# A change to a kernel

A Trainium2 kernel in raw Bass. Each change is traced through the code before it is run; then its result is given, and at the end why.

## The inputs

From the reference program:

~~~python
kernel_name = 'mk_adj_resnorm_d4_adj_r2_0249e4'
~~~

The reference program's inputs, by name, type and shape:

~~~text
x: float32 [8, 1024, 128]
adj: float32 [1024, 1024]
L0_gnn_weight: float32 [128, 128]
L0_gnn_bias: float32 [128]
L1_gnn_q: float32 [128, 128]
L1_gnn_k: float32 [128, 128]
L1_gnn_v: float32 [128, 128]
L2_gnn_g_w: float32 [257]
L2_gnn_g_b: float32 []
L2_gnn_weight: float32 [128, 128]
L2_gnn_bias: float32 [128]
L3_gnn_weight: float32 [3, 1, 128, 128]
L3_gnn_bias: float32 [1, 1, 128]
~~~

## The kernel

This version passes the check below. Parts that the changes do not touch are left out, as marked.

~~~python
import concourse.bass as bass
from concourse import mybir
from contextlib import ExitStack
import numpy as np
F32 = mybir.dt.float32
F16 = mybir.dt.float16
U32 = mybir.dt.uint32
ALU = mybir.AluOpType
ACT = mybir.ActivationFunctionType
AX = mybir.AxisListType
B, N, D = 8, 1024, 128
P = 128
C = N // P
# ... lines 14 to 18 left out
X_UP = 16.0
SUM_UP = 4096.0
SJ_UP = 1024.0
W_DOWN = 1.0 / 32
# ... lines 23 to 25 left out
LO_UP = 2048.0
# ... lines 27 to 31 left out
LN_ARG = (4, 4, 5, 4)
LN_LINKS = (5, 5, 6, 5)
DVE_COPIES = 1
END_PARTS = ((0, 6), (6, 8))
END = 4
L2_LINKS = 4
# ... lines 38 to 43 stand in the diff
    def __init__(self, eng, sem, b, per):
        self.eng, self.sem, self.base, self.per, self.n = eng, sem, b * per, per, 0
    def mark(self, ins):
# ... lines 47 to 57 left out
        self.x3, self.xq, self.gr, self.pq, self.u, self.outb, self.acc = x3, xq, gr, pq, u, outb, acc
def adj_resnorm(nc, x, adj, adj_t, w_first, w2, w3, rows, out):
    ctx = ExitStack()
    with ctx:
# ... lines 62 to 68 left out
        a_hi = sb("a_hi", [P, C, N], F16)
        a_lo = sb("a_lo", [P, C, N], F16)
# ... lines 71 to 87 left out
        x0 = sb("x0", [P, C, D])
        xmax, xpow, xinv, c_y0 = (sb(n_, [P, 1]) for n_ in ("xmax", "xpow", "xinv", "c_y0"))
        x0s = sb("x0s", [P, 2, C, D], F16)
# ... lines 91 to 95 left out
        vhis = (sb("vhi", [P, C, AVW], F16), sb("vhib", [P, C, AVW], F16))
        vhss = (sb("vhs", [P, C, AVW], F16), sb("vhsb", [P, C, AVW], F16))
        vlos = (sb("vlo", [P, C, D], F16), sb("vlob", [P, C, D], F16))
        att = sb("att", [P, RING, N])
        p_hi, p_lo = sb("p_hi", [P, RING, N], F16), sb("p_lo", [P, RING, N], F16)
        xas = (sb("xa", [P, C, D]), sb("xb1", [P, C, D]))
        qT, kT, w0_sb, v_sb, m_sb = (xas[1][:, j] for j in range(5))
        x2s = sb("x2s", [P, 2, C, D], F16)
# ... lines 104 to 112 left out
        xq = sb("xq", [P, 2, N], F16)
# ... lines 114 to 116 left out
        stats = sb("stats", [P, 5, C, 2, 3])
        pair = sb("pair", [P, C, 2])
        minus_half = sb("minus_half", [P, C])
# ... lines 120 to 125 stand in the diff
        row_bufs.append(x2s[:].rearrange("p a c d -> p (a c d)").bitcast(F32))
        r0 = ps("r0", [P, N])
        r1 = ps("r1", [P, N])
# ... lines 129 to 134 stand in the diff
        z_end = Stage(cd(att[:, 0]), x1T, p_hi[:, 0:2], cd(att[:, 1]), cd(att[:, 2]), cd(att[:, 3]), r1)
        names = ("w_in bc_in wq_in iu_ok x_in x1_in ident_ok const_ok m_cp w3_c m_mm w_max w_sum w_red w_ok wj_c "
                 "dg_mm dg_hi dg_lo adj_hi adj_lo adj_up deg_ok sc_ok b3_ok "
                 "norm_sq norm_r dis_ok x_a x_b x_h x_max x_sum x_st x_hi x_lo "
                 "y0_mm y0_hi y0_lo p0_mm e0_c e0 x1t_mm x1t_hi x1t_lo g_mm g_hi g_lo v_mm v_hi v_s v_lo "
                 "s_mm th ex pm ph pl av_mm e1a e1a_c x2_hi sj_c e1b "
                 "sj_l xx_mm xb_c xb_ok y2_mm y2_hi y2_lo rr_mm p2_mm l2_c x3t_mm x3t_hi x3t_lo "
                 "r_mm r_hi r_lo p_mm p_cp u_mm u_ok t_mm q_ok q_hi q_lo o_mm fa f_c stored").split()
        names += [f"ln{k_}{end}" for k_ in range(4) for end in ("", "_r", "_v", "_a")]
        S = {n_: sem(n_) for n_ in names}
# ... lines 145 to 147 left out
        def half(h):
            return slice(h * HALF, (h + 1) * HALF)
        def chunk(c):
            return slice(c * P, (c + 1) * P)
        def half_chunks(h):
            return slice(h * C // 2, (h + 1) * C // 2)
        def is_first(i, n):
            return isinstance(i, int) and i == n
# ... lines 156 to 164 left out
        def _(sp):
            for h in range(2):
                sp.dma_start(x0[:, half_chunks(h)], x[0][:, half_chunks(h)]).then_inc(S[("x_a", "x_b")[h]], 16)
            for c in range(C):
                sp.dma_start(adjT[:, c, :], adj_t[chunk(c)]).then_inc(adj_in[c], 16)
# ... lines 170 to 173 left out
            for c in range(C):
# ... lines 175 to 179 left out
                sp.dma_start(row_bufs[c % len(row_bufs)], adj[chunk(c)]).then_inc(row_in[c], 16)
            out_v = out.rearrange("b (c p) d -> b p c d", p=P)
            sp.wait_ge(S["e0"], 1)
            sp.dma_start(x0[:], x[2]).then_inc(S["x_in"], 16)
            for i in range(2, B):
                if i < B - 1:
                    sp.wait_ge(S["e0"], i + 1)
                    sp.dma_start(x0[:], x[i + 1]).then_inc(S["x_in"], 16)
# ... lines 188 to 191 left out
            for h, (first, end) in enumerate(END_PARTS):
                sp.wait_ge(S["ln3_v"], h + 1)
                sp.wait_ge(S["ln3_a"], B + h)
                sp.dma_start(out_v[B - 1][:, first:end], z_end.outb[:, first:end]).then_inc(S["stored"], 16)
            sp.wait_ge(S["stored"], 16 * (B + 1))
        @block.gpsimd
        def _(pool):
# ... lines 199 to 206 left out
            def norm_root(k_, b):
                pool.wait_ge(S[f"ln{k_}"], LN_LINKS[k_] * b + LN_ARG[k_])
# ... lines 209 to 219 left out
            for i in range(1, B - 1):
                norm_root(2, i - 1)
                if i >= 2:
                    norm_root(3, i - 2)
                norm_root(1, i)
# ... lines 225 to 231 stand in the diff
            norm_root(3, B - 3)
            norm_root(3, B - 2)
            for h, part in enumerate(END_PARTS):
                hc = slice(*part)
                pool.wait_ge(S["ln3"], LN_LINKS[3] * (B - 1) + LN_ARG[3] * (h + 1))
                nc.gpsimd.tensor_tensor(small[:, END, ROOT, hc], small[:, END, ARG, hc], minus_half[:, hc],
                                        ALU.pow).then_inc(S["ln3_r"], 1)
        @block.scalar
        def _(act):
            def copy(dst, src, scale=1.0, **more):
                return nc.scalar.activation(dst, src, ACT.Copy, scale=scale, **more)
            def x0_hi(b):
                act.wait_ge(S["x_st"], 5 * (b + 1))
                copy(x0s[:, 0], x0_of(b)[:], xinv[:]).then_inc(S["x_hi"], 1)
            def first_x0_hi(h):
                act.wait_ge(S["x_st"], 5)
                copy(x0s[:, 0, half_chunks(h)], x0[:, half_chunks(h)], xinv[:]).then_inc(S["x_hi"], 1)
            for c in range(C):
                act.wait_ge(adj_in[c], 16)
                if c < C - 1:
                    copy(a_hi[:, c], adjT[:, c], ADJ_UP).then_inc(S["adj_hi"], 1)
                else:
                    for h in range(2):
                        copy(a_hi[:, c, half(h)], adjT[:, c, half(h)], ADJ_UP).then_inc(S["adj_hi"], 1)
# ... lines 256 to 258 left out
                if c == 1:
                    act.wait_ge(S["m_mm"], 1)
                    copy(m_sb, m7[:, 2 * P:3 * P]).then_inc(S["m_cp"], 1)
            def scale_adj(first, last_):
                for c in range(first, last_):
                    act.wait_ge(S["adj_lo"], c + 1 if c < C - 1 else C + 1)
                    copy(adjT[:, c], adjT[:, c], LO_UP * P_UP).then_inc(S["adj_up"], 1)
            def degrees(first, last_):
                for c in range(first, last_):
                    act.wait_ge(row_in[c], 16)
                    copy(junk[:, c * N:(c + 1) * N] if c < C - 1 else last_junk, row_bufs[c % len(row_bufs)], accum_out=deg[:, c:c + 1]).then_inc(S["deg_ok"], 1)
# ... lines 270 to 275 left out
            def norm(k_, b, t, first, end=C):
                act.wait_ge(S[f"ln{k_}"], LN_LINKS[k_] * (b + 1))
# ... lines 278 to 282 left out
            def copy_x2(b):
# ... lines 284 to 287 left out
                copy(x2s[:, 0], xas[b % 2][:], X_UP).then_inc(S["x2_hi"], 1)
            def y2_hi(b, h):
                act.wait_ge(S["y2_mm"], 2 * b + h + 1)
                copy(yT[:, 0, half(h)], y2_src(b, h), Y2_DOWN).then_inc(S["y2_hi"], 1)
            def x3t_hi(z, b, h):
                act.wait_ge(S["x3t_mm"], 2 * b + h + 1)
                copy(z.xq[:, 0, half(h)], z.acc[:, half(h)], X_UP).then_inc(S["x3t_hi"], 1)
# ... lines 295 to 299 left out
            def p_copy(z, b):
                act.wait_ge(S["p_mm"], b + 1)
                copy(z.pq[:], cd(z.acc[:]), R_DOWN * Q_DOWN).then_inc(S["p_cp"], 1)
# ... lines 303 to 309 left out
            def y0_hi(b, h, src):
                act.wait_ge(S["y0_mm"], 2 * b + h + 1)
                copy(yT[:, 0, half(h)], src, Y0_DOWN).then_inc(S["y0_hi"], 1)
            def x1t_hi(b, src):
                for h in range(2):
                    act.wait_ge(S["x1t_mm"], 2 * b + h + 1)
                    copy(xts[b % 2][:, 0, half(h)], src[:, half(h)], X_UP).then_inc(S["x1t_hi"], 1)
            def g_hi(b, src):
                for h in range(2):
                    act.wait_ge(S["g_mm"], 2 * b + h + 1)
                    copy(gs[b % 2][:, 0, half(h)], src[:, half(h)], W_DOWN).then_inc(S["g_hi"], 1)
            def v_hi(b, src):
                for h in range(2):
                    act.wait_ge(S["v_mm"], 2 * b + h + 1)
                    copy(vhis[b % 2][:, half_chunks(h), 0:D], cd(src[:])[:, half_chunks(h)], W_DOWN).then_inc(S["v_hi"], 1)
            def v_whole(b, src):
# ... lines 326 to 331 stand in the diff
            def exponent(i, t):
                t8, s = i * C, t % RING
                act.wait_ge(S["s_mm"], t8 + t + 1)
                if RING <= t8 + t < FULL * C + RING:
# ... lines 336 to 342 stand in the diff
            def p_hi_part(i, t):
                t8, s = i * C, t % RING
                act.wait_ge(S["pm"], t8 + t + 1)
                act.wait_ge(S["av_mm"], max(t8 + t - RING + 1, FULL * C))
                copy(p_hi[:, s], att[:, s], 1.0 / LO_UP).then_inc(S["ph"], 1)
# ... lines 348 to 352 left out
            def start():
                scale_adj(0, 3)
                y0_hi(0, 0, r1[:, half(0)])
                y0_hi(0, 1, r1[:, half(1)])
                degrees(0, 3)
                x0_hi(1)
                for h in range(2):
                    act.wait_ge(S["dg_mm"], h + 1)
                    copy(d_hi[:, half(h)], r0[:, half(h)], 1.0 / ADJ_UP).then_inc(S["dg_hi"], 1)
                scale_adj(3, C)
                degrees(3, 6)
                act.wait_ge(S["p0_mm"], 2)
                y0_hi(1, 0, m7[:])
                norm(0, 0, xas[0], V_CHUNKS)
                x1t_hi(0, r1)
                degrees(6, 7)
                g_hi(0, r2)
                y0_hi(1, 1, av[:, 2])
                v_whole(0, r1)
                for t in range(C):
                    exponent(0, t)
                    if t == 5:
                        degrees(7, 8)
                    if t == 6:
                        norm(0, 1, xas[1], V_CHUNKS)
                x1t_hi(1, r0)
                g_hi(1, r1)
                v_whole(1, r0)
                for t in range(C):
                    exponent(1, t)
                    if t == 3:
                        norm(1, 0, xas[0], V_CHUNKS)
                        copy_x2(0)
                act.wait_ge(S["p0_mm"], 4)
                y2_hi(0, 0)
                x0_hi(2)
# ... lines 389 to 400 stand in the diff
                    act.wait_ge(S["y0_mm"], 2 * (i + 1))
                    x0_hi(i + 1)
                y2_hi(i - 1, 1)
                if not last:
                    bias_rows()
                act.wait_ge(S["p2_mm"], i)
                y0_hi(i + 1, 0, r1[:, half(0)])
                norm(2, i - 1, x3, V_CHUNKS)
                if last:
                    norm(3, i - 2, outb, 0, C // 2)
                    act.wait_ge(S["o_mm"], 2 * (i - 1))
                for h in range(2):
                    x3t_hi(z_all, i - 1, h)
                y0_hi(i + 1, 1, r1[:, half(1)])
                r_hi(z_all, i - 1, 0)
                if last:
                    act.wait_ge(S["q_lo"], 2 * (i - 1))
                p_copy(z_all, i - 1)
                r_hi(z_all, i - 1, 1)
                for h in range(2):
                    row_squares(i + 1, h)
                norm(1, i, xas[i % 2], V_CHUNKS)
                q_hi(z_all, i - 1, 0)
                if last:
                    norm(3, i - 2, outb, C // 2)
                copy_x2(i)
                q_hi(z_all, i - 1, 1)
                norm(0, i + 1, xas[(i + 1) % 2], V_CHUNKS)
# ... lines 429 to 435 stand in the diff
                front(i)
                back(i)
# ... lines 438 to 444 stand in the diff
                l_.then_inc(S["ln1_a"], 1)
# ... lines 446 to 456 stand in the diff
            act.wait_ge(S["p2_mm"], B - 1)
            for h in range(2):
                y2_hi(B - 1, h)
            act.wait_ge(S["o_mm"], 2 * (B - 2))
# ... lines 461 to 478 left out
            for h, (first, end) in enumerate(END_PARTS):
                act.wait_ge(S["ln3"], LN_LINKS[3] * (B - 1) + 2 * LN_ARG[3] + 1 + h)
# ... lines 481 to 485 left out
        def _(dve):
            tt = nc.vector.tensor_tensor
            ts = nc.vector.tensor_scalar
            stt = nc.vector.scalar_tensor_tensor
# ... lines 490 to 497 left out
            def ln_arg(k_, b, cs=slice(0, C), at=None, before=0):
                ch = Count(dve, S[f"ln{k_}"], b, LN_ARG[k_])
                ch.base, ch.n = LN_LINKS[k_] * b + before, 1
                ch.wait()
                at = k_ if at is None else at
                st, sm = stats[:, at, cs], small[:, at, :, cs]
                me, mo = st[:, :, 0, 1], st[:, :, 1, 1]
                tt(sm[:, 0], me, mo, ALU.subtract)
                ch.mark(stt(sm[:, 2], st[:, :, 0, 2], 0.0 if k_ == 3 else D * EPS, st[:, :, 1, 2], ALU.add, ALU.add))
                stt(sm[:, 4], me, -1.0, mo, ALU.mult, ALU.subtract)
                ch.wait()
                if k_ == 3:
                    stt(sm[:, 1], sm[:, 0], 0.25, sm[:, 0], ALU.mult, ALU.mult)
                    ch.link(stt(sm[:, 3], sm[:, 2], 1.0 / D, eps_deg[:, cs], ALU.mult, ALU.add))
                    ch.mark(tt(sm[:, ARG], sm[:, 3], sm[:, 1], ALU.add))
                else:
                    ch.link(stt(sm[:, 1], sm[:, 0], 0.25, sm[:, 0], ALU.mult, ALU.mult))
                    if k_ == 2:
                        ch.link(stt(sm[:, 3], sm[:, 2], 1.0 / D, sm[:, 1], ALU.mult, ALU.add))
                        ch.mark(tt(sm[:, ARG], sm[:, 3], dis2[:, cs], ALU.mult))
                    else:
                        ch.mark(stt(sm[:, ARG], sm[:, 2], 1.0 / D, sm[:, 1], ALU.mult, ALU.add))
                ch.end()
# ... lines 521 to 567 left out
            def first_x0_lo(h):
                hc = half_chunks(h)
# ... lines 570 to 656 left out
            def split_lo(dst, src, scale, hi, name, count):
                dve.wait_ge(S[name + "_hi"], count)
                stt(dst, src, scale, hi, ALU.mult, ALU.subtract).then_inc(S[name + "_lo"], 1)
            def y2_lo(b, h):
                split_lo(yT[:, 1, half(h)], y2_src(b, h), Y2_DOWN, yT[:, 0, half(h)], "y2", 2 * b + h + 1)
            def sums_read(b, src):
                dve.wait_ge(S["xx_mm"], b + 1)
                nc.vector.tensor_copy(xs[:, 0:3], src[:, 0:3]).then_inc(S["xb_c"], 1)
# ... lines 665 to 672 left out
            def l2_read(ch, b, src):
                dve.wait_ge(S["rr_mm"], b + 1)
                nc.vector.tensor_copy(tmp[:, 0], src[:, 0:P])
                ch.mark(tt(r2b[:], src[:, P:2 * P], b2_bc[:], ALU.add))
# ... lines 677 to 696 left out
            def u_part(z, b):
# ... lines 698 to 700 left out
                stt(z.u[:], cd(r2), c_u, b3_rows[:], ALU.mult, ALU.add).then_inc(S["u_ok"], 1)
            def q_part(z, b, h):
                hc = half_chunks(h)
# ... lines 704 to 713 left out
            def end_sum(b, h):
                hc = half_chunks(h)
                dve.wait_ge(S["o_mm"], 2 * b + h + 1)
                stt(u[:, hc], cd(r0[:])[:, hc], c_o, u[:, hc], ALU.mult, ALU.add).then_inc(S["fa"], 1)
            def row_sums(b):
                ch = Count(dve, S["e1a_c"], b, 2)
                dve.wait_ge(S["av_mm"], C * (b + 1))
# ... lines 721 to 726 left out
            def attention_residual(b, j):
                o = (j % 3) * AVW
                xa = xas[b % 2]
                return stt(xa[:, j], av[:, j // 3, o:o + D], rinv[:, j:j + 1], xa[:, j], ALU.mult, ALU.add)
            def sj_low():
                return tt(one_sj[:, :, 2], sj[:], one_sj[:, :, 1], ALU.subtract)
            def sj_step(ch, b, step, low=True):
                if step == 0:
                    dve.wait_ge(S["ln1_a"], b + 1 + is_first(b, B - 1))
                    dve.wait_ge(S["ln1_v"], b + 1 + is_first(b, B - 1))
                    ch.link(tt(tmp[:], xas[b % 2][:], row(wj_bc[:]), ALU.mult))
                if step == 1:
                    ch.link(nc.vector.tensor_reduce(sj[:], tmp[:], AX.X, ALU.add))
                    nc.vector.tensor_copy(one_sj[:, :, 1], sj[:])
                if step == 2:
                    ch.link(tt(tmp[:], xas[b % 2][:], row(wi_bc[:]), ALU.mult))
                    if low:
                        sj_low()
                if step == 3:
                    ch.link(nc.vector.tensor_reduce(sig[:], tmp[:], AX.X, ALU.add))
                    ch.link(ts(sig[:], sig[:], wr_gb[:, 1:2], None, ALU.add))
                    ch.end()
            def x2_lo(b):
                dve.wait_ge(S["x2_hi"], b + 1)
                stt(x2s[:, 1], xas[b % 2][:], X_UP, x2s[:, 0], ALU.mult, ALU.subtract).then_inc(S["e1b"], 1)
            def mask(i, t):
                t8, s = i * C, t % RING
                dve.wait_ge(S["ex"], t8 + t + 1)
                tt(att[:, s], att[:, s], adjT[:, t, :], ALU.mult).then_inc(S["pm"], 1)
            def p_lo_part(i, t):
                t8, s = i * C, t % RING
                dve.wait_ge(S["ph"], t8 + t + 1 - FULL * C)
                stt(p_lo[:, s], p_hi[:, s], -LO_UP, att[:, s], ALU.mult, ALU.add).then_inc(S["pl"], 1)
            def y0_lo(b, h, src):
                split_lo(yT[:, 1, half(h)], src, Y0_DOWN, yT[:, 0, half(h)], "y0", 2 * b + h + 1)
            def x1t_lo(b, src):
                for h in range(2):
                    split_lo(xts[b % 2][:, 1, half(h)], src[:, half(h)], X_UP, xts[b % 2][:, 0, half(h)], "x1t", 2 * b + h + 1)
            def g_lo(b, src):
                for h in range(2):
                    split_lo(gs[b % 2][:, 1, half(h)], src[:, half(h)], W_DOWN, gs[b % 2][:, 0, half(h)], "g", 2 * b + h + 1)
# ... lines 768 to 774 stand in the diff
                    self.ch = Count(dve, S["e0_c"], 0, row_links(b + 1) - row_links(b))
                    self.ch.base = row_links(b)
                    self.scale = small[:, 4, 2, 0:1]
                def begin(self):
                    self.ch.link(ts(self.scale, c_y0[:], c_w0, None, ALU.mult))
                def y_half(self, h, src):
                    hc = half_chunks(h)
# ... lines 782 to 809 left out
            def start():
# ... lines 811 to 872 left out
                l_.then_inc(S["e1a"], 1)
                mask(1, 1)
                dve.wait_ge(S["e1a"], 1)
# ... lines 876 to 884 left out
                sj_ch = Count(dve, S["sj_c"], 0, 5)
# ... lines 886 to 891 left out
                sj_low().then_inc(S["sj_l"], 1)
                mask(1, 7)
                l2_ch = Count(dve, S["l2_c"], 0, L2_LINKS)
# ... lines 895 to 900 left out
                l2_read(l2_ch, 0, r0)
                l2_rank_one(l2_ch, z_all, 0)
                y2_lo(0, 1)
                return l2_ch
            def relu_residual(i):
                dve.wait_ge(S["fa"], 2 * (i - 1))
# ... lines 907 to 926 stand in the diff
                    if t == 3:
# ... lines 928 to 934 stand in the diff
            def back(i, l2_ch):
                last = i >= 2
                xa, xn = xas[i % 2], xas[(i + 1) % 2]
                sj_ch = Count(dve, S["sj_c"], i, 5)
                if last:
                    y2_lo(i - 1, 1)
# ... lines 941 to 957 left out
                l_.then_inc(S["e1a"], 1)
# ... lines 959 to 963 left out
                dve.wait_ge(S["e1a"], i + 1)
# ... lines 965 to 982 left out
                q_lo(z_all, i - 1, 1)
                for k_ in range(2):
# ... lines 985 to 1042 stand in the diff
            sums(B - 1)
            for h in range(2):
                x3t_lo(z_all, B - 2, h)
            sj_step(sj_ch, B - 1, 2, False)
            sj_step(sj_ch, B - 1, 3)
            for h in range(2):
# ... lines 1049 to 1055 stand in the diff
            ln_begin(2, B - 1, z_end.x3)
            u_part(z_all, B - 2)
            q_part(z_all, B - 2, 0)
# ... lines 1059 to 1076 left out
            dve.wait_ge(S["fa"], 2 * (B - 1))
            dve.wait_ge(S["stored"], 16 * (B - 2))
            stt(outb[:], u[:], 0.0, x3[:], ALU.max, ALU.add).then_inc(S["f_c"], 1)
# ... lines 1080 to 1083 left out
            def end_part(h, first, end):
                hc = slice(first, end)
                dve.wait_ge(S["o_mm"], 2 * B - 1 + h)
                stt(z.u[:, hc], cd((r1[:], r2)[h])[:, hc], c_o, z.u[:, hc], ALU.mult, ALU.add).then_inc(S["fa"], 1)
                dve.wait_ge(S["fa"], 2 * B - 1 + h)
                stt(z.outb[:, hc], z.u[:, hc], 0.0, z.x3[:, hc], ALU.max, ALU.add).then_inc(S["f_c"], 1)
                dve.wait_ge(S["f_c"], B + h)
                chunk_stats(END, z.outb, range(first, end)).then_inc(S["ln3"], 1)
# ... lines 1092 to 1107 left out
        def _(pe):
            mm = nc.tensor.matmul
# ... lines 1110 to 1116 left out
            mm(m7[:, 4:5], ones[:], xmax[:], start=True, stop=True).then_inc(S["x_sum"], 1)
            keep_busy(2)
            pe.wait_ge(S["wq_in"], 16)
            pe.wait_ge(S["x_st"], 1)
            mm(m7[:, 2 * P:3 * P], qT, kT, start=True, stop=True).then_inc(S["m_mm"], 1)
            pe.wait_ge(S["ident_ok"], 3)
            keep_busy(11)
            def split_product(dst, s_hi, s_lo, m_hi, m_lo, start, stop):
                mm(dst, s_hi, m_hi, start=start, stop=False, skip_group_check=True)
                mm(dst, s_hi, m_lo, start=False, stop=False, skip_group_check=True)
                return mm(dst, s_lo, m_hi, start=False, stop=stop, skip_group_check=True)
# ... lines 1128 to 1144 left out
            def laplacian_part(dst, src, h, first, end):
                for j in range(h * C // 2, (h + 1) * C // 2):
                    for m in range(first, end):
                        l_ = split_product(dst[:, chunk(j)], a_hi[:, m, chunk(j)], a_lo[:, m, chunk(j)],
                                           src[:, 0, chunk(m)], src[:, 1, chunk(m)], m == 0 and j == h * C // 2, m == C - 1)
                return l_
# ... lines 1151 to 1173 left out
            def loop_blocks():
                for h in range(2):
                    for m in range(h * C // 2, (h + 1) * C // 2):
                        dst = r0[:, chunk(m)]
                        mm(dst, ident_up[:], a_hi[:, m, chunk(m)], start=True, stop=False, skip_group_check=True)
                        mm(dst, ident_up[:], a_lo[:, m, chunk(m)], start=False, stop=False, skip_group_check=True)
# ... lines 1180 to 1195 stand in the diff
                            skip_group_check=True)
                l_.then_inc(S["xx_mm"], 1)
            def sums_w2(dst, b):
                pe.wait_ge(S["xb_ok"], b + 1)
                mm(dst[:, 0:P], xb[:, 0], w2_sb[:], start=True, stop=True)
                mm(dst[:, P:2 * P], xb[:, 1], w2_sb[:], start=True, stop=True).then_inc(S["rr_mm"], 1)
            def weights_sum(part, first, end):
                pe.wait_ge(S["w_max"], end)
                mm(m7[:, 3 * P:3 * P + end - first], ones[:], wmax[:, first:end], start=True, stop=True).then_inc(S["w_sum"], 1)
            for c in range(C):
                if c == 3:
                    weights_sum(0, 0, 3)
                if c in (0, C // 2):
                    pe.wait_ge(S["x_lo"], 1 + 2 * c // C)
# ... lines 1210 to 1222 left out
            def row_max_sum(b):
                pe.wait_ge(S["x_max"], b + 1)
                mm(m7[:, 4:5], ones[:], xmax[:], start=True, stop=True).then_inc(S["x_sum"], 1)
# ... lines 1226 to 1230 left out
            def g_product(b, dst):
                xt = xts[b % 2]
                for h in range(2):
                    pe.wait_ge(S["x1t_lo"], 2 * b + h + 1)
                    split_product(dst[:, half(h)], ms[:, 0], ms[:, 1], xt[:, 0, half(h)], xt[:, 1, half(h)],
                                  True, True).then_inc(S["g_mm"], 1)
            def v_product(b, dst):
                for h in range(2):
# ... lines 1239 to 1245 stand in the diff
                l_.then_inc(S["s_mm"], 1)
            def next_scores(i, t):
                pe.wait_ge(S["th"], i * C + t - 1)
# ... lines 1249 to 1260 stand in the diff
                vhi, vlo, vhs = vhis[i % 2], vlos[i % 2], vhss[i % 2]
                pe.wait_ge(S["pl"], (i - FULL) * C + t + 1)
                for j in range(C):
                    o = (j % 3) * AVW
                    acc = av[:, j // 3, o:o + D + 1]
                    mm(acc, p_hi[:, s, chunk(j)], vhi[:, t, 0:D + 1], start=(t == 0 and j % 3 == 0), stop=False,
                       skip_group_check=True)
                    mm(acc[:, 0:D], p_hi[:, s, chunk(j)], vlo[:, t, :], start=False, stop=False, skip_group_check=True)
                    l_ = mm(acc, p_lo[:, s, chunk(j)], vhs[:, t, 0:D + 1], start=False, stop=(t == C - 1),
                            skip_group_check=True)
                l_.then_inc(S["av_mm"], 1)
            def start():
# ... lines 1273 to 1278 left out
                pe.wait_ge(S["x_lo"], 3)
# ... lines 1280 to 1287 left out
                pe.wait_ge(S["g_lo"], 2)
# ... lines 1289 to 1293 left out
                pe.wait_ge(S["v_hi"], 2)
# ... lines 1295 to 1302 left out
                pe.wait_ge(S["th"], C - 1)
                x1_t(1, r0)
                attend(0, 5)
                pe.wait_ge(S["th"], C)
                g_product(1, r1)
                v_product(1, r0)
                pe.wait_ge(S["g_lo"], 4)
# ... lines 1310 to 1312 left out
                pe.wait_ge(S["v_hi"], 4)
# ... lines 1314 to 1317 left out
                pe.wait_ge(S["e1a"], 1)
# ... lines 1319 to 1324 left out
                pe.wait_ge(S["x_st"], 11)
                pe.wait_ge(S["e1b"], 1)
# ... lines 1327 to 1334 left out
                pe.wait_ge(S["th"], 2 * C)
                pe.wait_ge(S["sj_l"], 1)
                sum_x2(r0)
                adj_x2_part(0, 4, r0)
                adj_x2_part(0, 5, r0)
                attend(1, 6)
                sums_w2(r0, 0)
# ... lines 1342 to 1366 stand in the diff
                adj_x2(1)
                pe.wait_ge(S["e1a"], i)
                attend(i, 0)
                next_scores(i, 4)
                attend(i, 1)
# ... lines 1372 to 1398 stand in the diff
                    pe.wait_ge(S["x_lo"], i + 3)
                    adj_x0(0, 0, ahead)
                pe.wait_ge(S["y2_lo"], 2 * i)
                pe.wait_ge(S["th"], (i + 1) * C)
                project(r0, yT, w2s[:, 0], w2s[:, 1]).then_inc(S["p2_mm"], 1)
                pe.wait_ge(S["x_lo"], i + 3)
# ... lines 1405 to 1408 left out
                transpose_half(r0, x3, 0).then_inc(S["x3t_mm"], 1)
                pe.wait_ge(S["ln2_a"], i)
                transpose_half(r0, x3, 1).then_inc(S["x3t_mm"], 1)
                adj_x0(1, C - 3)
                pe.wait_ge(S["e1a"], i + 1)
                for h in range(2):
                    pe.wait_ge(S["x3t_lo"], 2 * (i - 1) + h + 1)
                    project_half(r2, xq, w3s[:, 0, 0], w3s[:, 0, 1], h).then_inc(S["r_mm"], 1)
                project(r0, xq, w3s[:, 1, 0], w3s[:, 1, 1]).then_inc(S["p_mm"], 1)
# ... lines 1418 to 1423 left out
                project_half(r2, xq, w3s[:, 2, 0], w3s[:, 2, 1], 1).then_inc(S["u_mm"], 1)
                laplacian_part(r0, rs, 0, C // 2, C).then_inc(S["t_mm"], 1)
                apply_laplacian(r0, rs, C // 2, C).then_inc(S["t_mm"], 1)
                pe.wait_ge(S["q_lo"], 2 * i - 1)
                laplacian_part(r0, xq, 0, 0, C // 2)
                pe.wait_ge(S["q_ok"], 2 * i)
                laplacian_part(r0, xq, 1, 0, C // 2)
                x1_t(i + 1, r1)
                pe.wait_ge(S["q_lo"], 2 * i)
                laplacian_part(r0, xq, 0, C // 2, C).then_inc(S["o_mm"], 1)
# ... lines 1434 to 1440 stand in the diff
                                       src[:, 0, chunk(m)], src[:, 1, chunk(m)], m == 0, m == C - 1)
                return l_
            def x3_t(z, b):
# ... lines 1444 to 1447 left out
            def r_product(z, b):
                for h in range(2):
                    pe.wait_ge(S["x3t_lo"], 2 * b + h + 1)
                    project_half(r2, z.xq, w3s[:, 0, 0], w3s[:, 0, 1], h).then_inc(S["r_mm"], 1)
            def p_product(z):
                project(z.acc, z.xq, w3s[:, 1, 0], w3s[:, 1, 1]).then_inc(S["p_mm"], 1)
            def u_product(z, b):
                pe.wait_ge(S["r_lo"], 2 * b + 1)
                project_half(r2, z.xq, w3s[:, 2, 0], w3s[:, 2, 1], 0)
                pe.wait_ge(S["r_lo"], 2 * b + 2)
                project_half(r2, z.xq, w3s[:, 2, 0], w3s[:, 2, 1], 1).then_inc(S["u_mm"], 1)
            start()
            back(1)
# ... lines 1461 to 1476 stand in the diff
            sums_w2(av[:, 2], B - 1)
            pe.wait_ge(S["e1a"], B + 1)
            r_product(z_all, B - 2)
# ... lines 1480 to 1482 left out
            apply_laplacian(r0, rs, 0, C // 2).then_inc(S["t_mm"], 1)
# ... lines 1484 to 1489 left out
            last_chunk(r0, rs, C // 2, C).then_inc(S["t_mm"], 1)
# ... lines 1491 to 1495 left out
            for h in range(2):
                apply_laplacian(r0, xq, h * C // 2, (h + 1) * C // 2).then_inc(S["o_mm"], 1)
            pe.wait_ge(S["q_lo"], 2 * B)
            for h, (first, end) in enumerate(END_PARTS):
                if h == 1:
                    pe.wait_ge(S["u_ok"], B)
                apply_laplacian((r1, r2)[h], z_end.xq, first, end).then_inc(S["o_mm"], 1)
# ... lines 1503 to 1529 left out
~~~

## The check

Each version is built for the chip and then run in the instruction-level simulator with its race detector on. The run must end, and the outputs must be finite and agree with the reference within bounds. A version can fail by a data race, a semaphore race, a deadlock, NaN or inf, wrong values, a read of memory that it has not written, or a refusal by the build. The simulator fills memory that was never written with NaN and refuses most reads of bytes that still belong to an earlier tile. The race detector takes semaphore waits and drains, with what follows from them, as order. Queue order serves between TensorE's matmuls and transposes, except in the row-tile case below; on another engine it does not order a compute instruction's write after an earlier compute instruction's read, whatever the distance. It also counts as data races, when nothing orders them, two engines on one PSUM bank and 32-partition quadrant, reads included; two matmuls from different row tiles of one tiling mode into one bank and quadrant; and two Pool instructions in which different Q7 cores both read or both write the same 16 partitions, the cores being counted from each operand's start partition. A wait on an engine's compute instruction covers its earlier compute instructions. Most reads of SBUF or PSUM bytes last written under another tensor's name are refused, padding included.

## Change 1, to the kernel above

~~~diff
--- before.py
+++ after.py
@@ -38,6 +38,7 @@
 V_CHUNKS = 5
 AVW = 130
 FULL = 2
+END_FULL = C - 3
 RING = 4
 AHEAD = 3
 class Count:
@@ -120,6 +121,7 @@
         small = sb("small", [P, 5, 8, C])
         rsum, rinv = sb("rsum", [P, 9]), sb("rinv", [P, C])
         v_full = [t[:].rearrange("p r n -> p (r n)").bitcast(F32)[:, 0:C * AVW].rearrange("p (c d) -> p c d", c=C) for t in (p_hi, p_lo)]
+        v_end = x0[:].rearrange("p c d -> p (c d)")[:, 0:(C - END_FULL) * AVW].rearrange("p (c d) -> p c d", d=AVW)
         junk = att[:].rearrange("p r n -> p (r n)").bitcast(F16)
         last_junk = u[:].rearrange("p c d -> p (c d)").bitcast(F16)[:, 0:N]
         row_bufs = [t[:].rearrange("p c d -> p (c d)") for t in (pq, u, tmp)]
@@ -129,6 +131,12 @@
         av = ps("av", [P, 3, HALF])
         m7 = ps("m7", [P, HALF])
         r2 = av[:].rearrange("p a n -> p (a n)")[:, 0:N]
+        def is_full(i, t):
+            return isinstance(i, int) and (i < FULL or (i == B - 1 and t >= END_FULL))
+        def scores_at(i, t):
+            if i >= 2 and t == 0:
+                return r2
+            return (r1, r0)[(t + (i != 1)) % 2]
         def cd(ap):
             return ap.rearrange("p (c d) -> p c d", c=C)
         z_all = Stage(x3, xq, rs, pq, u, outb, r0)
@@ -225,7 +233,7 @@
                 row_root(i + 1)
                 norm_root(0, i + 1)
             for h in range(2):
-                pool.wait_ge(S["ln1"], LN_LINKS[1] * (B - 1) + LN_ARG[1] * (h + 1))
+                pool.wait_ge(S["ln1"], LN_LINKS[1] * (B - 1 + h) + LN_ARG[1])
                 inverse_root(small[:, 1, ROOT, half_chunks(h)], small[:, 1, ARG, half_chunks(h)]).then_inc(S["ln1_r"], 1)
             norm_root(2, B - 2)
             norm_root(2, B - 1)
@@ -326,6 +334,9 @@
                 for h in range(2):
                     act.wait_ge(S["v_mm"], 2 * b + h + 1)
                     copy(v_full[b][:, half_chunks(h), 0:D], cd(src[:])[:, half_chunks(h)], W_DOWN / LO_UP).then_inc(S["v_hi"], 1)
+            def v_whole_end(src):
+                act.wait_ge(S["v_mm"], 2 * B)
+                copy(v_end[:, :, 0:D], cd(src[:])[:, END_FULL:], W_DOWN / LO_UP).then_inc(S["v_hi"], 1)
             def v_scaled(b):
                 act.wait_ge(S["v_hi"], 2 * (b + 1))
                 copy(vhss[b % 2][:, :, 0:D], vhis[b % 2][:, :, 0:D], 1.0 / LO_UP).then_inc(S["v_s"], 1)
@@ -336,7 +347,7 @@
                     act.wait_ge(S["av_mm"], t8 + t - RING + 1)
                 elif t8 + t >= RING:
                     act.wait_ge(S["pl"], t8 + t - RING + 1 - FULL * C)
-                dst = (r1, r0)[(t + (i == 0)) % 2]
+                dst = scores_at(i, t)
                 nc.scalar.activation(att[:, s], dst[:], ACT.Tanh, scale=c_tanh).then_inc(S["th"], 1)
                 act.wait_ge(S["th"], t8 + t + 1)
                 nc.scalar.activation(att[:, s], att[:, s], ACT.Exp, scale=TANH_CAP).then_inc(S["ex"], 1)
@@ -389,12 +400,15 @@
             def front(i):
                 for t in range(C):
                     exponent(i, t)
-                    if t >= 1:
+                    if t == 0 and i == B - 1:
+                        v_scaled(i)
+                    if t >= 1 and not is_full(i, t - 1):
                         p_hi_part(i, t - 1)
                     if t == 5 and i < B - 1:
                         act.wait_ge(S["p0_mm"], 2 * (i + 1))
                         y2_hi(i - 1, 0)
-                p_hi_part(i, C - 1)
+                if not is_full(i, C - 1):
+                    p_hi_part(i, C - 1)
             def back(i):
                 last = i >= 2
                 if last:
@@ -429,7 +443,10 @@
                 x1t_hi(i + 1, r1)
                 g_hi(i + 1, r2)
                 v_hi(i + 1, r1)
-                v_scaled(i + 1)
+                if i == B - 2:
+                    v_whole_end(r1)
+                else:
+                    v_scaled(i + 1)
             start()
             back(1)
             for i in range(2, B - 1):
@@ -438,7 +455,7 @@
             front(B - 1)
             xa = xas[(B - 1) % 2]
             def last_norm(h):
-                act.wait_ge(S["ln1"], LN_LINKS[1] * (B - 1) + 2 * LN_ARG[1] + 1 + h)
+                act.wait_ge(S["ln1"], LN_LINKS[1] * (B + h))
                 for j in range(h * C // 2 + C // 4, (h + 1) * C // 2):
                     l_ = nc.scalar.activation(xa[:, j], xa[:, j], ACT.Identity, scale=small[:, 1, ROOT, j:j + 1],
                                               bias=small[:, 1, SHIFT, j:j + 1])
@@ -446,11 +463,11 @@
             def last_x2(h):
                 act.wait_ge(S["ln1_v"], B + h)
                 act.wait_ge(S["ln1_a"], B + h)
-                copy(x2s[:, 0, half_chunks(h)], xa[:, half_chunks(h)], X_UP).then_inc(S["x2_hi"], 1)
+                copy(x0s[:, 0, half_chunks(h)], xa[:, half_chunks(h)], X_UP).then_inc(S["x2_hi"], 1)
             y2_hi(B - 2, 0)
-            y2_hi(B - 2, 1)
             last_norm(0)
             last_x2(0)
+            y2_hi(B - 2, 1)
             last_norm(1)
             last_x2(1)
             norm(2, B - 2, x3, V_CHUNKS)
@@ -768,7 +785,8 @@
             def v_lo(b, src):
                 for h in range(2):
                     hc = half_chunks(h)
-                    split_lo(vlos[b % 2][:, hc], cd(src[:])[:, hc], W_DOWN, vhis[b % 2][:, hc, 0:D], "v", 2 * b + h + 1)
+                    split_lo(vlos[b % 2][:, hc], cd(src[:])[:, hc], W_DOWN, vhis[b % 2][:, hc, 0:D], "v",
+                             2 * b + h + 1 + (b == B - 1 and h == 1))
             class Rows:
                 def __init__(self, b):
                     self.b, self.xa = b, xas[b % 2]
@@ -907,20 +925,23 @@
                 if i > 2:
                     dve.wait_ge(S["stored"], 16 * (i - 2))
                 stt(outb[:], u[:], 0.0, x3[:], ALU.max, ALU.add).then_inc(S["f_c"], 1)
-            def front(i):
+            def front(i, sj_ch):
                 nxt = i < B - 1
                 l2_ch = Count(dve, S["l2_c"], i - 1, L2_LINKS)
-                sums_read(i - 1, m7)
+                mask(i, 0)
+                sums_read(i - 1, m7 if nxt else av[:, 2])
                 if nxt:
                     x0_scale_read(i + 1)
                 sums(i - 1)
-                mask(i, 0)
-                l2_read(l2_ch, i - 1, m7)
+                if nxt:
+                    sj_step(sj_ch, i - 1, 3)
+                l2_read(l2_ch, i - 1, m7 if nxt else av[:, 2])
                 if nxt:
                     x0_scales(i + 1)
                 for t in range(1, C):
                     mask(i, t)
-                    p_lo_part(i, t - 1)
+                    if not is_full(i, t - 1):
+                        p_lo_part(i, t - 1)
                     if t == 4:
                         dve.wait_ge(S["f_c"], i - 1)
                         l2_rank_one(l2_ch, z_all, i - 1)
@@ -928,7 +949,8 @@
                         relu_residual(i)
                     if t == 5 and nxt:
                         y2_lo(i - 1, 0)
-                p_lo_part(i, C - 1)
+                if not is_full(i, C - 1):
+                    p_lo_part(i, C - 1)
                 if nxt:
                     x0_lo(i + 1)
                 return l2_ch
@@ -985,58 +1007,67 @@
                     sj_step(sj_ch, i, k_)
                 x1t_lo(i + 1, r1)
                 sj_step(sj_ch, i, 2)
+                g_lo(i + 1, r2)
                 end_sum(i - 1, 0)
-                g_lo(i + 1, r2)
                 v_lo(i + 1, r1)
                 if i + 2 < B:
                     x0_max(i + 2)
+                else:
+                    sj_step(sj_ch, i, 3)
+                    dve.wait_ge(S["x_lo"], B + 1)
+                    nc.vector.memset(v_end[:, :, D:D + 1], 1.0 / LO_UP)
                 end_sum(i - 1, 1)
-                sj_step(sj_ch, i, 3)
-            back(1, start())
+                return sj_ch
+            sj_ch = back(1, start())
             for i in range(2, B - 1):
-                back(i, front(i))
-            front(B - 1)
+                sj_ch = back(i, front(i, sj_ch))
+            front(B - 1, None)
             xa = xas[(B - 1) % 2]
             dve.wait_ge(S["f_c"], B - 2)
             ln_stats(3, B - 3, outb)
             row_sums(B - 1)
-            def last_arg(h):
+            def last_residual(h):
                 for j in range(h * C // 2, (h + 1) * C // 2):
                     l_ = attention_residual(B - 1, j)
                 l_.then_inc(S["e1a"], 1)
+            def last_stats(h):
                 dve.wait_ge(S["e1a"], B + h)
                 chunk_stats(1, xa, range(h * C // 2, (h + 1) * C // 2)).then_inc(S["ln1"], 1)
-                ln_arg(1, B - 1, half_chunks(h), None, LN_ARG[1] * h)
             def last_norm(h):
                 dve.wait_ge(S["ln1_r"], B + h)
                 shift(small[:, 1, :, half_chunks(h)]).then_inc(S["ln1"], 1)
-                dve.wait_ge(S["ln1"], LN_LINKS[1] * (B - 1) + 2 * LN_ARG[1] + 1 + h)
+                dve.wait_ge(S["ln1"], LN_LINKS[1] * (B + h))
                 for j in range(h * C // 2, h * C // 2 + C // 4):
                     l_ = ts(xa[:, j], xa[:, j], small[:, 1, ROOT, j:j + 1], small[:, 1, SHIFT, j:j + 1], ALU.mult, ALU.add)
                 l_.then_inc(S["ln1_v"], 1)
             def last_x2_lo(h):
                 hc = half_chunks(h)
                 dve.wait_ge(S["x2_hi"], B + h)
-                stt(x2s[:, 1, hc], xa[:, hc], X_UP, x2s[:, 0, hc], ALU.mult, ALU.subtract).then_inc(S["e1b"], 1)
-            last_arg(0)
-            last_arg(1)
+                stt(x0s[:, 1, hc], xa[:, hc], X_UP, x0s[:, 0, hc], ALU.mult, ALU.subtract).then_inc(S["e1b"], 1)
+            last_residual(0)
+            last_stats(0)
+            ln_arg(1, B - 1, half_chunks(0))
+            last_residual(1)
+            last_norm(0)
+            last_stats(1)
+            last_x2_lo(0)
+            ln_arg(1, B - 1, half_chunks(1), None, LN_LINKS[1])
             y2_lo(B - 2, 0)
-            last_norm(0)
             y2_lo(B - 2, 1)
             last_norm(1)
-            last_x2_lo(0)
-            last_x2_lo(1)
             l2_ch = Count(dve, S["l2_c"], B - 2, L2_LINKS)
             l2_ch.n = 2
             l2_row(l2_ch, z_all)
+            last_x2_lo(1)
             l2_end(l2_ch, z_all, B - 2)
             ln_begin(2, B - 2, x3)
             sj_ch = Count(dve, S["sj_c"], B - 1, 5)
             for k_ in range(2):
                 sj_step(sj_ch, B - 1, k_)
             ln_shift(2, B - 2)
+            dve.wait_ge(S["ln2"], LN_LINKS[2] * (B - 1))
+            sj_low().then_inc(S["sj_l"], 1)
             ln_norm(2, B - 2, x3)
-            sj_low().then_inc(S["sj_l"], 1)
             y2_lo(B - 1, 0)
             y2_lo(B - 1, 1)
             sums_read(B - 1, av[:, 2])
@@ -1049,7 +1080,7 @@
                 r_lo(z_all, B - 2, h)
             l2_ch = Count(dve, S["l2_c"], B - 1, L2_LINKS)
             l2_read(l2_ch, B - 1, av[:, 2])
-            dve.wait_ge(S["pl"], C * (B - FULL))
+            dve.wait_ge(S["av_mm"], C * B)
             l2_rank_one(l2_ch, z_end, B - 1)
             l2_row(l2_ch, z_end)
             l2_end(l2_ch, z_end, B - 1)
@@ -1180,16 +1211,17 @@
                         l_ = mm(dst, ident_up[:], ident_up[:], start=False, stop=True, skip_group_check=True)
                     l_.then_inc(S["dg_mm"], 1)
             def adj_x2_part(b, part, dst=None):
+                xs2 = x0s if is_first(b, B - 1) else x2s
                 h, m0 = part // 4, 2 * (part % 4)
                 if part == 4 and dst is None:
                     pe.wait_ge(S["y2_lo"], 2 * b + 1)
                 dst = m7[:] if dst is None else dst[:, half(h)]
                 for m in range(m0, m0 + 2):
-                    l_ = split_product(dst, x2s[:, 0, m], x2s[:, 1, m], a_hi[:, m, half(h)], a_lo[:, m, half(h)],
+                    l_ = split_product(dst, xs2[:, 0, m], xs2[:, 1, m], a_hi[:, m, half(h)], a_lo[:, m, half(h)],
                                        m == 0, m == C - 1)
                 if part % 4 == 3:
                     l_.then_inc(S["y2_mm"], 1)
-            def sum_x2(dst):
+            def sum_x2(dst, x2s=x2s):
                 for j in range(C):
                     mm(dst[:, 0:3], x2s[:, 0, j], one_sj[:, j], start=(j == 0), stop=False, skip_group_check=True)
                     l_ = mm(dst[:, 0:2], x2s[:, 1, j], one_sj[:, j, 0:2], start=False, stop=(j == C - 1),
@@ -1239,7 +1271,7 @@
                     project_half(dst, xts[b % 2], vs[:, 0], vs[:, 1], h).then_inc(S["v_mm"], 1)
             def scores(i, t):
                 xt, g = xts[i % 2], gs[i % 2]
-                dst = (r1, r0)[(t + (i == 0)) % 2]
+                dst = scores_at(i, t)
                 for h in range(2):
                     l_ = split_product(dst[:, half(h)], xt[:, 0, chunk(t)], xt[:, 1, chunk(t)],
                                        g[:, 0, half(h)], g[:, 1, half(h)], True, True)
@@ -1249,12 +1281,13 @@
                 scores(i, t)
             def attend(i, t):
                 s = t % RING
-                if i < FULL:
-                    pe.wait_ge(S["v_hi"], 2 * (i + 1))
+                if is_full(i, t):
+                    vf = v_full[i][:, t] if i < FULL else v_end[:, t - END_FULL]
+                    pe.wait_ge(S["v_hi"], 2 * (i + 1) + (i == B - 1))
                     pe.wait_ge(S["pm"], i * C + t + 1)
                     for j in range(C):
                         o = (j % 3) * AVW
-                        l_ = mm(av[:, j // 3, o:o + D + 1], att[:, s, chunk(j)], v_full[i][:, t, 0:D + 1],
+                        l_ = mm(av[:, j // 3, o:o + D + 1], att[:, s, chunk(j)], vf[:, 0:D + 1],
                                 start=(t == 0 and j % 3 == 0), stop=(t == C - 1), skip_group_check=True)
                     l_.then_inc(S["av_mm"], 1)
                     return
@@ -1342,25 +1375,49 @@
                 adj_x2_part(0, 6, r0)
                 attend(1, 7)
                 adj_x2_part(0, 7, r0)
+            def last_front():
+                i = B - 1
+                pe.wait_ge(S["e1b"], i)
+                pe.wait_ge(S["y2_lo"], 2 * (i - 1))
+                adj_x2_part(i - 1, 0)
+                pe.wait_ge(S["th"], i * C + 1)
+                sum_x2(av[:, 2])
+                pe.wait_ge(S["fa"], 2 * (i - 1))
+                next_scores(i, 2)
+                sums_w2(av[:, 2], i - 1)
+                next_scores(i, 3)
+                adj_x2_part(i - 1, 1)
+                next_scores(i, 4)
+                pe.wait_ge(S["l2_c"], L2_LINKS * (i - 1) + 1)
+                pe.wait_ge(S["e1a"], i)
+                attend(i, 0)
+                next_scores(i, 5)
+                attend(i, 1)
+                next_scores(i, 6)
+                attend(i, 2)
+                adj_x2_part(i - 1, 2)
+                next_scores(i, 7)
+                for t in range(3, C):
+                    attend(i, t)
+                adj_x2_part(i - 1, 3)
+                pe.wait_ge(S["th"], (i + 1) * C)
+                for part in range(4, 8):
+                    adj_x2_part(i - 1, part, r0)
             def front(i):
-                nxt = i < B - 1
                 def adj_x2(part):
                     if part == 0:
                         pe.wait_ge(S["l2_c"], L2_LINKS * (i - 1) + 1)
                     adj_x2_part(i - 1, part)
                 pe.wait_ge(S["v_lo"], 2 * (i + 1 - FULL))
-                scores(i, 0)
-                pe.wait_ge(S["fa"], 2 * (i - 1))
                 scores(i, 1)
-                if nxt:
-                    pe.wait_ge(S["y2_lo"], 2 * (i - 1))
-                    row_max_sum(i + 1)
+                pe.wait_ge(S["y2_lo"], 2 * (i - 1))
+                row_max_sum(i + 1)
                 pe.wait_ge(S["e1b"], i)
                 pe.wait_ge(S["y2_lo"], 2 * (i - 1))
                 sum_x2(m7)
+                pe.wait_ge(S["fa"], 2 * (i - 1))
                 next_scores(i, 2)
-                if nxt:
-                    pe.wait_ge(S["x_st"], 5 * (i + 1) + 1)
+                pe.wait_ge(S["x_st"], 5 * (i + 1) + 1)
                 sums_w2(m7, i - 1)
                 next_scores(i, 3)
                 adj_x2(0)
@@ -1372,27 +1429,17 @@
                 adj_x2(2)
                 next_scores(i, 5)
                 attend(i, 2)
-                if nxt:
-                    adj_x2(3)
+                adj_x2(3)
                 next_scores(i, 6)
                 attend(i, 3)
                 next_scores(i, 7)
                 attend(i, 4)
-                if nxt:
-                    adj_x2(4)
-                    attend(i, 5)
-                    for part in range(5, 8):
-                        adj_x2(part)
-                    attend(i, 6)
-                    attend(i, 7)
-                else:
-                    attend(i, 5)
-                    attend(i, 6)
-                    attend(i, 7)
-                    adj_x2(3)
-                    pe.wait_ge(S["th"], (i + 1) * C)
-                    for part in range(4, 8):
-                        adj_x2_part(i - 1, part, r0)
+                adj_x2(4)
+                attend(i, 5)
+                for part in range(5, 8):
+                    adj_x2(part)
+                attend(i, 6)
+                attend(i, 7)
             def back(i):
                 ahead = 2 * is_first(i, 1)
                 if ahead:
@@ -1434,7 +1481,17 @@
                 pe.wait_ge(S["u_ok"], i)
                 g_product(i + 1, r2)
                 v_product(i + 1, r1)
-                laplacian_part(r0, xq, 1, C // 2, C).then_inc(S["o_mm"], 1)
+                laplacian_part(r0, xq, 1, C // 2, 5)
+                pe.wait_ge(S["g_lo"], 2 * (i + 2))
+                scores(i + 1, 0)
+                if i == B - 2:
+                    laplacian_part(r0, xq, 1, 5, 6)
+                    pe.wait_ge(S["v_lo"], 2 * (B - FULL))
+                    pe.wait_ge(S["v_hi"], 2 * B + 1)
+                    scores(B - 1, 1)
+                    laplacian_part(r0, xq, 1, 6, C).then_inc(S["o_mm"], 1)
+                else:
+                    laplacian_part(r0, xq, 1, 5, C).then_inc(S["o_mm"], 1)
             def last_chunk(dst, src, first, end):
                 for m in range(first, end):
                     l_ = split_product(dst[:, chunk(C - 1)], a_hi[:, m, chunk(C - 1)], a_lo[:, m, chunk(C - 1)],
@@ -1461,16 +1518,19 @@
             for i in range(2, B - 1):
                 front(i)
                 back(i)
-            front(B - 1)
+            last_front()
+            pe.wait_ge(S["e1b"], B)
+            adj_x2_part(B - 1, 0, r1)
+            adj_x2_part(B - 1, 1, r1)
             pe.wait_ge(S["y2_lo"], 2 * (B - 1))
-            pe.wait_ge(S["th"], C * B)
             project(r0, yT, w2s[:, 0], w2s[:, 1]).then_inc(S["p2_mm"], 1)
-            for first in (0, 2):
-                pe.wait_ge(S["e1b"], B + first // 2)
-                for part in (first, first + 1, first + 4, first + 5):
-                    adj_x2_part(B - 1, part, r1)
+            adj_x2_part(B - 1, 4, r1)
+            adj_x2_part(B - 1, 5, r1)
+            pe.wait_ge(S["e1b"], B + 1)
+            for part in (2, 3, 6, 7):
+                adj_x2_part(B - 1, part, r1)
             pe.wait_ge(S["sj_l"], 2)
-            sum_x2(av[:, 2])
+            sum_x2(av[:, 2], x0s)
             x3_t(z_all, B - 2)
             pe.wait_ge(S["y2_lo"], 2 * B)
             project(r1, yT, w2s[:, 0], w2s[:, 1]).then_inc(S["p2_mm"], 1)
~~~

### Trace

1. Hunks in order.
   - `END_FULL = 5`.
   - `v_end`, a 3×130 F32 view of `x0`.
   - `is_full` and `scores_at`: for i >= 2 slot 0 goes to `r2` (banks 0 and 1 of `av`).
   - Pool `ln1` waits.
   - ACT: `v_whole_end`, tanh source, `v_scaled` moved for the last batch, `p_hi_part` skipped for t >= 5, `last_norm` counts, `x0s` in place of `x2s`, `y2_hi` order.
   - DVE: `v_lo` count, `front` order, `sj_step` 3 deferred, memset of `v_end`, last half-by-half norm, `sj_low` earlier, `pl` wait replaced by `av_mm`.
   - PE: `xs2`, `sum_x2` parameter, `attend` full path, new `last_front`, reduced `front`, scores issued inside `back`, new tail.

2. Does `v_end` fit in `x0`, and is `x0` free? 390 of 1024 F32 elements are used. The last DMA into `x0` is `x[7]`, issued at i=6; no later one exists. ACT writes after `wait_ge(S["v_mm"], 2 * B)`. That product needs `x1t_lo`, hence batch 7's first norm, hence the residual that reads `x0`. The row code is left out, but x1 depends on it. DVE's memset follows `v_lo(7)`, whose h=1 wait on `v_hi` 17 carries the same chain, plus `x_lo` >= 9; `pe.wait_ge(S["x_lo"], i + 3)` for batch i+1 confirms 9 for batch 7. ACT writes columns 0:128 and DVE column 128, so the bytes are disjoint.

3. Does PE see both parts of `v_end`? `attend(7,5)` waits `v_hi` >= 16+1. Batches 0 to 7 give 16 and `v_whole_end` gives the 17th. The memset has no increment, but the `pm` >= 62 wait covers a DVE mask issued after it. Column 129 is never read. Both operands are F32, as with `v_full`. Scale: `att` times v·W_DOWN/LO_UP, with ones column 1/LO_UP, matches p_hi = att/LO_UP against v·W_DOWN.

4. PSUM conflict between `v_whole_end` and `v_lo` in `r1`? `v_whole_end` reads chunks 5..7, which is the bank of half 1. `v_lo(7,0)` waits 15 and reads half 0. `v_lo(7,1)` waits 14+1+1+1 = 17, after `v_whole_end`. No two engines meet in a bank there.

5. Score banks. For i>=2: t=0 in `r2`, odd t in `r1`, even t in `r0`.
   - `scores(i+1, 0)` overwrites g's PSUM result; `wait_ge(S["g_lo"], 2 * (i + 2))` covers both readers, since `g_lo` waits on `g_hi`. At i=1 that is 6, batches 0..2.
   - `scores(i,1)` in `r1` waits `v_lo`: 2 for i=2, 12 for i=7, plus `v_hi` 17.
   - `next_scores(i,2)` in `r0` needs `end_sum(i-2, 1)` done: `fa` >= 2(i-1) stands before it in both fronts.
   - t=3 waits tanh of t=1, t=4 waits t=2, t=7 waits t=5.
   - `attend(i,0)` overwrites `r2` only after `pl` for t=0, which follows tanh of t=0.
   - i=0 and i=1 keep their old parity.

6. Laplacian split: half 1 runs m=4, then 5, then 6..7 in `back(6)`; start only at m==0, stop at m==7. The scores between go to other banks, so the accumulation group in `r0` is untouched. `end_sum(i-1,0)` reads the other bank.

7. Deadlock in `back(6)`? PE waits `g_lo` 16; DVE now issues `g_lo` before `end_sum`. PE waits `v_lo` 12 and `v_hi` 17 before the second `o_mm`; DVE reaches `end_sum(5,1)` only after `v_lo`, and ACT reaches `v_whole_end` after `v_mm`. Nothing there waits for that `o_mm` first.

8. `last_front`, i=7. `m7` takes y2 parts 0..3 after `y2_lo` >= 12, batches 0..5. `sum_x2(av[:, 2])`: the bank's earlier readers are batch 6's residuals, covered by `e1a` >= 7 in `back(6)`. The low part of `one_sj` precedes `v_lo(7)`, already waited for. `sums_w2` waits `xb_ok`, after DVE's copy. `attend(7,0)` restarts bank 2 after `l2_c` and after `pl`, both past `l2_read`.
   Progress: mask(7,0) lets `p_hi(0)` go. Exponent 2 needs only `next_scores(2)`, which precedes `sums_w2`. `p_hi(1)` needs mask 1, after `l2_read`, after `sums_w2`, which needs none of these. `next_scores(5)` needs exponent 3, after `p_hi(1)`. The cycle suspected here does not close.

9. Counters with skipped parts. `pl` ends at 40+5 = 45. `exponent(7,7)` asks 63-4+1-16 = 44. The old wait for 48 is replaced by `av_mm` >= 64, which also protects `att` slots 1..3 now read by PE before `z_end` reuses them. `p_hi_part` and `p_lo_part` use the same `is_full`, so `ph` and `pl` stay paired.

10. `v_scaled(7)` after `exponent(7,0)`: does PE wait for it? `attend(7,0)` waits `pl` 41, that DVE op waited `ph` 41, and ACT issued that after `v_scaled`; a wait on an engine's compute instruction covers its earlier compute instructions. `vhss[1]` was last read by batch 5.

11. `ln1` for the last batch, base 35: stats 36, arg 37..39, shift 40, stats 41, arg with `before`=5 waits 41 and ends at 44, shift 45. Pool waits 39 and 44, ACT and DVE 40 and 45. All increments are DVE's and in sequence. `e1a` is 8 and 9, `x2_hi` 8 and 9, `e1b` 8 and 9. In-place norm of half 0 follows the stats read, since 40 lies beyond 36.

12. `x0s` reuse. PE's reads of batch 7's `x0s` finish before `y0_mm` 16, which ACT waits for in `y0_hi(7,1)`. DVE writes after `x2_hi`. PE reads the halves after `e1b` 8 and 9: m 0..3 first, 4..7 later. Parts 0,1,4,5,2,3,6,7 give start at m=0 and stop at m=7 in each bank of `r1`.

13. Tail order. PE waits `e1b` 8 before `project`; DVE issues `last_x2_lo(0)` before the y2 lows; ACT issues `y2_hi(6,0)`, norm, x2 of half 0, then `y2_hi(6,1)`, all satisfiable. `project(r0)` follows `y2_lo` 14, both reads of `r0` half 1 done. `sum_x2(av[:, 2], x0s)` follows `e1b` 9, past all residual reads.

14. `sj_low` earlier: it reads `sj` and column 1 of `one_sj`. The wait `ln2` >= 6*7 = 42 is the shift, issued after the copy, so the read is ordered; `sj_l` 2 then reaches PE.

15. Deferred `sj_step(…, 3)`: does `tmp` survive until it? `l2_read` overwrites `tmp[:, 0]` only after it, and `ch.link` waits. The bodies of `sums` and `x0_scale_read` are left out; `sums(B - 1)` already ran before step 3 in the tail, so `sums` does not need `sig`. For batch 6 step 3 stays in `back`.

16. No fault was found. The riskiest new access is the read of `v_end` in `attend`, closed by `pe.wait_ge(S["v_hi"], 2 * (i + 1) + (i == B - 1))` with the `pm` wait after it. The residue is in left-out lines (`sums`, `x0_scale_read`, the row code). The forecast is that the version passes.

Verdict before the run: it passes the check (chance of passing: 85 in 100).

### Result

The version passed the check. It also gave the right result on a Trainium2 chip.

## Why change 1 passed

A near version failed with a data race:

~~~text
PsumBankConflict: PSUM bank conflict (core 0): DVE READ(r1) and the earlier Activation READ(r1) both use PSUM bank 3, partitions 0-31, and nothing orders them: the earlier instruction is Activation instruction #551 and engine DVE is only synchronized with Activation instructions through #550.
Prior Instruction I-1262 : ACT Activation wait:S[v_mm]>=16 out=[dt.float32@x0_set:[[1024, 128], [130, 3], [1, 128]]] in=[dt.float32@r1_set+640:[[1024, 128], [1, 384]], 0, 0.0000152587890625, 0] func=ActivationFunctionType.Copy  update:S[v_hi]++1
[cut]
~~~

From that version to this one:

~~~diff
--- before.py
+++ after.py
@@ -786,5 +786,6 @@
                 for h in range(2):
                     hc = half_chunks(h)
-                    split_lo(vlos[b % 2][:, hc], cd(src[:])[:, hc], W_DOWN, vhis[b % 2][:, hc, 0:D], "v", 2 * b + h + 1)
+                    split_lo(vlos[b % 2][:, hc], cd(src[:])[:, hc], W_DOWN, vhis[b % 2][:, hc, 0:D], "v",
+                             2 * b + h + 1 + (b == B - 1 and h == 1))
             class Rows:
                 def __init__(self, b):
~~~

The weakest place is bank 3, half 1 of `r1`. For the last batch `v_whole_end` adds a third ACT read of the v product, `cd(src[:])[:, END_FULL:]`: 3 chunks from element 5·128 = 640, 384 elements. `v_lo(7, 1)` reads elements 512 to 1023 of `r1`, which are the same bank, on DVE.

`v_hi` counts two copies per batch, so the ordinary copies of batch 7 end at 16, and `v_whole_end` makes 17. The old count, `2 * b + h + 1`, is 16 for b=7, h=1. It covers the second ordinary copy and leaves the third read unordered. The added `(b == B - 1 and h == 1)` makes it 17.

The near version's message names this pair: an Activation read of `r1_set+640`, output in `x0_set`, `update:S[v_hi]++1`, against a DVE read of `r1`, with ACT known only through #550 while the copy is #551. That the DVE instruction is `v_lo(7, 1)` is likely: the message does not name it, but the two versions differ only in that wait.

The deciding rule is in the stated check and the PSUM page: two engines on one bank and quadrant conflict, reads included. `v_lo(7, 0)` waits 15 and reads bank 2's half, so it needs no more.

The trace in hindsight. Step 4 decided it: it recounted 14+1+1+1 = 17, and the near run confirms that this wait is needed.

One statement in step 8 is false. Step 8, "Exponent 2 needs only `next_scores(2)`": `exponent(7, 2)` also waits `pl` >= 58-4+1-16 = 39, and on the ACT queue follows `p_hi_part(7, 0)`, hence mask(7,0). Batch 6 brings `pl` to 40 and mask 0 precedes `sums_read`, so no cycle closes.

Step 16 ranked the `v_end` read as riskiest; the near run shows the fault in the `r1` read of step 4.

Steps 2 and 15 rested in part on left-out row code, `sums` and `x0_scale_read`. The pass settles for the simulator the doubts about `x0` reuse, `tmp` and the tail's progress; the chip run gave the right result.

To carry over. When a change adds another reader of a PSUM result on one engine, recount the semaphore wait of every other engine that reads the same bank and quadrant, since two reads there conflict as well.
